# A change to a kernel

A Trainium2 kernel in Tile. Each change is traced through the code before it is run; then its result is given, and at the end why.

## The inputs

The reference program's inputs, by name, type and shape:

~~~text
x: float32 [16, 1024, 64]
adj: int32 [1024, 1024]
L0_gnn_W: float32 [64, 64]
L0_gnn_a: float32 [128, 1]
L1_gnn_w0: float32 [1, 1]
L1_gnn_b0: float32 [1]
L1_gnn_wa: float32 [64]
L1_gnn_ba: float32 [64]
L2_gnn_W: float32 [64, 64]
L2_gnn_a: float32 [128, 1]
L3_gnn_Wh: float32 [4, 64, 64]
L3_gnn_bh: float32 [4, 64]
L3_gnn_Wo: float32 [64, 256]
L3_gnn_bo: float32 [64]
L3_gnn_gamma: float32 [64]
L3_gnn_beta: float32 [64]
~~~

## The kernel

This version passes the check below. Parts that the changes do not touch are left out, as marked.

~~~python
from contextlib import ExitStack
import concourse.bass as bass
import concourse.tile as tile
from concourse import bass_isa, mybir
from concourse.masks import make_identity
from concourse._compat import with_exitstack
F32 = mybir.dt.float32
F32R = mybir.dt.float32r
BF16 = mybir.dt.bfloat16
I32 = mybir.dt.int32
AF = mybir.ActivationFunctionType
ALU = mybir.AluOpType
AX = mybir.AxisListType
P = 128
# ... lines 15 to 46 left out
):
    nc = tc.nc
    B, N, D = x.shape
    C = N // P
    H = L3_Wh.shape[0]
    HD = H * D
    NP = HD // P
    GB = 4
    NG = B // GB
    HALF = N // 2
    CH = C // 2
    const = ctx.enter_context(tc.tile_pool(name="const", bufs=1))
    xpool = ctx.enter_context(tc.tile_pool(name="x", bufs=1))
    small = ctx.enter_context(tc.tile_pool(name="small", bufs=4))
    ep = ctx.enter_context(tc.tile_pool(name="ep", bufs=2))
    ps_s = ctx.enter_context(tc.tile_pool(name="ps_s", bufs=2, space=bass.MemoryType.PSUM))
    ps_t = ctx.enter_context(tc.tile_pool(name="ps_t", bufs=2, space=bass.MemoryType.PSUM))
    ps_a = ctx.enter_context(tc.tile_pool(name="ps_a", bufs=2, space=bass.MemoryType.PSUM))
# ... lines 65 to 72 left out
    ident = const.tile([P, P], F32, tag="ident", name="ident")
# ... lines 74 to 130 left out
    waiting = []
# ... lines 132 to 158 left out
    def gat_layer(pool, b, w, w2, masks, name):
# ... lines 160 to 177 left out
        total = small.tile([P, C], F32, tag="total", name=f"total_{name}_{b}")
        held = {}
# ... lines 180 to 191 left out
        def finish(o):
            rt = small.tile([P, C], F32, tag="rt", name="rt")
# ... lines 194 to 210 left out
    with tc.tile_pool(name="gT", bufs=1) as gtp:
        gT = gtp.tile([P, C, N], F32, tag="gT", name="gT")
        with tc.tile_pool(name="l0m", bufs=1) as l0m, tc.tile_pool(name="stage", bufs=2) as stage, tc.tile_pool(
            name="l0", bufs=2
        ) as l0:
# ... lines 216 to 232 left out
            for b in range(1, B):
                load_x(b)
            for b in range(B):
                gat_layer(l0, b, w, w2, masks0, "l0")
            deg = l1c.tile([P, C], F32, tag="deg", name="deg")
            for c in range(C):
# ... lines 239 to 241 left out
                for h in range(2):
                    pt = ps_t.tile([P, CH, P], F32, tag="t", name="pgT")
                    for j in range(CH):
                        k = h * CH + j
                        nc.tensor.transpose(pt[:, j, :], gr[:, k * P : (k + 1) * P], ident)
                    nc.scalar.copy(gT[:, h * CH : (h + 1) * CH, c * P : (c + 1) * P], pt)
# ... lines 248 to 257 left out
        with tc.tile_pool(name="l1", bufs=1) as l1:
            for g in range(NG):
# ... lines 260 to 305 left out
                for ic in range(C):
                    po = ps_a.tile([P, GB * 2 * D], F32, tag="acc", name=f"po{g}_{ic}")
                    for k in range(C):
                        nc.tensor.matmul(
                            po, gT[:, k, ic * P : (ic + 1) * P],
# ... lines 311 to 314 left out
                    nc.vector.scalar_tensor_tensor(
                        nd.rearrange("p b t d -> p (b t d)"),
                        fs.rearrange("p b t d -> p (b t d)"),
                        empty[:, ic : ic + 1], po, ALU.mult, ALU.add,
                    )
                    r = l1.tile([P, GB, D], F32, tag="r", name="r", bufs=2)
                    nc.vector.reciprocal(r, nd[:, :, 1, :])
# ... lines 322 to 330 left out
    with tc.tile_pool(name="l2", bufs=2) as l2:
        w, w2 = gat_weights(L2_W, L2_a, "l2")
        for b in range(B):
# ... lines 334 to 353 left out
    def heads(b):
        xT = features_on_partitions(l3, b)
        hT = l3.tile([P, NP, N], F32, tag="hT", name=f"hT_{b}")
        for n in range(NP):
            ph = ps_s.tile([P, N], F32, tag="s", name=f"phT_{b}_{n}")
# ... lines 359 to 363 left out
            nc.scalar.copy(hT[:, n, :], ph)
        hv = l3.tile([P, C, HD], F32, tag="hv", name=f"hv_{b}")
        for q in range(2):
            ph = ps_s.tile([P, CH, HD], F32, tag="s", name=f"phv_{b}_{q}")
# ... lines 368 to 375 left out
        held = {}
        def scores(n, ic):
            ss = [ps_s.tile([P, N], F32, tag="s", name="s") for _ in range(2)]
            for h in range(2):
                cols = slice(h * HALF, (h + 1) * HALF)
                for i, s in enumerate(ss):
# ... lines 382 to 386 left out
            if ic % CH == 0:
                held["total", n, ic // CH] = small.tile([P, CH, 2], F32, tag="total2", name="total2")
            total = held["total", n, ic // CH]
            es = []
            for i, s in enumerate(ss):
                e = l3.tile([P, N], F32, tag="e", name="e", bufs=6)
                row_exp(l3, s, masks[ic], e, total[:, ic % CH, i : i + 1])
                es.append(e)
            return es
        def product(n, ic, es):
            if ic % CH == 0:
                held["o"] = ps_a.tile([P, CH, 2, D], F32, tag="acc", name=f"o_{b}_{n}_{ic}")
            o = held["o"]
            for i, e in enumerate(es):
                at = (2 * n + i) * D
                times_values(l3, e, lambda k: hv[:, k, at : at + D], o[:, ic % CH, i, :])
            if ic % CH == CH - 1:
                finish(n, ic // CH, o, held.pop(("total", n, ic // CH)))
        def finish(n, q, o, total):
            rt = small.tile([P, CH, 2], F32, tag="rt2", name="rt2")
            nc.vector.reciprocal(rt, total)
            v = ep.tile([P, CH, 2 * D], F32, tag="v", name="v")
            nc.vector.tensor_tensor(
                v.rearrange("p c (i d) -> p (c i) d", i=2),
                o.rearrange("p c i d -> p (c i) d"),
                bc_last(rt.rearrange("p c i -> p (c i)"), D), ALU.mult,
# ... lines 413 to 419 left out
    def head_out(b):
        z = zs.pop(b)
        zT = l3.tile([P, NP, N], F32, tag="zT", name=f"zT_{b}", bufs=1)
        for n in range(NP):
            for q in range(2):
                pt = ps_t.tile([P, CH, P], F32, tag="t", name="pzT")
                for j in range(CH):
                    nc.tensor.transpose(
                        pt[:, j, :], z[:, q * CH + j, n * P : (n + 1) * P], ident
                    )
                nc.scalar.copy(
# ... lines 431 to 450 left out
        total = small.tile([P, C], F32, tag="total", name=f"total3_{b}")
        held = {}
        def scores(ic):
# ... lines 454 to 460 left out
            row_exp(l3, s, masks[ic], e, total[:, ic : ic + 1])
# ... lines 462 to 468 left out
        def finish(o):
            rt = small.tile([P, C], F32, tag="rt", name="rt")
            nc.vector.reciprocal(rt, total)
            v = ep.tile([P, C, D], F32, tag="v", name="v")
            nc.vector.tensor_tensor(v, o, bc_last(rt, D), ALU.mult)
            nc.vector.tensor_tensor(v, v, bc_mid(bo, C), ALU.add)
            leaky(v, v)
            m = ep.tile([P, C, D], F32, tag="m", name="m")
            res = ep.tile([P, C, D], F32, tag="res", name="res")
# ... lines 478 to 487 left out
    for b in range(1, B):
# ... lines 489 to 491 left out
    head_out(B - 1)
# ... lines 493 to 515 left out
):
    nc = tc.nc
    B, N, D = x.shape
    C = N // P
    H = L3_Wh.shape[0]
    HD = H * D
    NP = HD // P
    GB = 4
    NG = B // GB
    HALF = N // 2
    CH = C // 2
    const = ctx.enter_context(tc.tile_pool(name="const", bufs=1))
    xpool = ctx.enter_context(tc.tile_pool(name="x", bufs=1))
    small = ctx.enter_context(tc.tile_pool(name="small", bufs=4))
    ep = ctx.enter_context(tc.tile_pool(name="ep", bufs=2))
    early = ctx.enter_context(ExitStack())
    ps_t = early.enter_context(tc.tile_pool(name="ps_t", bufs=2, space=bass.MemoryType.PSUM))
    ps_a = early.enter_context(tc.tile_pool(name="ps_a", bufs=2, space=bass.MemoryType.PSUM))
# ... lines 534 to 544 left out
    ident = const.tile([P, P], F32, tag="ident", name="ident")
    make_identity(nc, ident)
    ident16 = const.tile([P, P], BF16, tag="ident16", name="ident16")
    nc.vector.tensor_copy(ident16, ident)
# ... lines 549 to 560 left out
    def transposed(dst, src, rows, cols):
        pt = ps_t.tile([P, HALF], F32, tag="t", name="wt")
        nc.tensor.transpose(pt[:cols, :rows], src, ident[:rows, :rows])
# ... lines 564 to 567 left out
    def catch_up():
        for task in [soon.pop(0) for _ in range(len(soon))]:
            task()
    def two_banks(name):
# ... lines 572 to 574 left out
        return [ps_t.tile([P, HALF], F32, tag="t", name=name) for _ in range(2)]
# ... lines 576 to 578 left out
        return ps_t.tile([P, HALF], F32, tag="t", name=name)
# ... lines 580 to 646 left out
    waiting = []
# ... lines 648 to 658 left out
        tiles = []
# ... lines 660 to 663 left out
    def adjacency(stage, a_sb, c):
# ... lines 665 to 669 left out
        pt = ps_t.tile([P, C, P], BF16, tag="t", name="paT")
        for k in range(C):
            nc.tensor.transpose(pt[:, k, :], gr_v[:, k, :], ident16)
        (nc.scalar.copy if c % 2 else nc.vector.tensor_copy)(aT[:, :, c * P : (c + 1) * P], pt)
    checks = []
    def gat_weights(W, a, name, zero_mean, queue):
# ... lines 676 to 682 stand in the diff
        a_sb = const.tile([D, 2], F32, tag=f"{name}_a", name=f"{name}_a")
        queue.dma_start(a_sb, a.rearrange("(t o) u -> o (t u)", o=D))
        for i in range(2):
            queue.dma_start(wd[i * D : (i + 1) * D, :], W)
        return dict(wd=wd, w1=w1, w4=w4, ind=ind, s12=s12, sums=sums, a=a_sb)
    def gat_setup(w, name, zero_mean):
        wd, w1, w4, ind, a_sb = (w[k] for k in ("wd", "w1", "w4", "ind", "a"))
# ... lines 690 to 693 left out
        def scores():
# ... lines 695 to 700 left out
            nc.vector.memset(ind, 0.0)
            for i in range(2):
                rows = slice(i * D, (i + 1) * D)
                nc.vector.tensor_copy(w4[rows, i : i + 1], wa[rows, 0:1])
                nc.vector.tensor_copy(w4[rows, 2 + i : 3 + i], wa[rows, 1:2])
            if not zero_mean:
# ... lines 707 to 713 stand in the diff
            for i in range(2):
                rows = slice(i * D, (i + 1) * D)
                end = (i + 1) * D - 1
                nc.vector.tensor_scalar(
                    h["less"][rows, rows], ident[rows, rows], ident[rows, end : end + 1], None, ALU.subtract
                )
                nc.vector.tensor_copy(ind[rows, i : i + 1], ident[rows, end : end + 1])
        def project():
# ... lines 722 to 727 left out
                nc.vector.tensor_copy(w_out[rows, i * D : (i + 1) * D], pw[rows, :D])
            nc.vector.tensor_copy(w_out[:, P : P + 2], ind)
            w["out"] = w_out
        return [turn, scores] + [others, project] * zero_mean
    def gat_layer(w, name, zero_mean, own, room=None):
        w1, w4, ind, s12, sums, w_out = (w[k] for k in ("w1", "w4", "ind", "s12", "sums", "out"))
# ... lines 734 to 740 stand in the diff
            if h == 0:
                if room and b == 0:
                    xT[b] = room["xT"]()
                else:
                    t = gp.tile([P, N], F32, tag="xT", name=f"xT_{name}_{b}")
                    xT[b] = [t[:, i * HALF : (i + 1) * HALF] for i in range(2)]
            pt = ps_t.tile([P, CH, P], F32, tag="t", name="pxT")
            for j in range(CH):
                nc.tensor.transpose(pt[:, j, :], x_pair(b, h * CH + j), ident)
            nc.scalar.copy(xT[b][h], pt.rearrange("p j q -> p (j q)"))
# ... lines 751 to 785 left out
        def exps_G(b, h):
            if h == 0:
                G[b] = gp.tile([P, 2, N], F32, tag="G", name=f"G_{name}_{b}")
# ... lines 789 to 792 left out
            exps_G(b, h)
        def prep_v(b):
            p = pq[b - b % 2][0][:, :, b % 2]
            v = gp.tile([P, C, D], F32, tag="vals", name=f"vals_{name}_{b}", bufs=3)
            for c in range(C):
                nc.scalar.activation(v[:, c, :F], xb(b)[:, c, :F], AF.Copy, scale=p[:, c : c + 1])
# ... lines 799 to 809 stand in the diff
                    e, G[b - b % 2][:, b % 2, :], pq[b - b % 2][1][:, k, b % 2 : b % 2 + 1], aT[:, k, :],
                    ALU.max, ALU.mult,
                )
                return e
# ... lines 814 to 821 stand in the diff
                        start=(k == 0), stop=(k == C - 1),
                    )
                if zero_mean:
                    return
                held[k] = e
                for kk in range(k - 3, k + 1) if k % 4 == 3 else ():
                    ee = held.pop(kk)
# ... lines 829 to 847 stand in the diff
                    for j in range(CH):
                        nc.tensor.matmul(
                            o[:, j // 2, j % 2, :], y[:, j * P : (j + 1) * P], w_out, start=True, stop=True
                        )
# ... lines 852 to 860 stand in the diff
                        nc.tensor.matmul(
# ... lines 862 to 881 stand in the diff
                    if zero_mean:
                        for j in range(CH):
                            c = h * CH + j
                            nc.scalar.activation(
                                held["v"][:, c, :], po[:, j // 2, j % 2, :], AF.Copy, scale=rt[:, c : c + 1]
                            )
                        continue
                    nc.vector.tensor_tensor(
                        held["v"][:, h * CH : (h + 1) * CH, :].rearrange("p (t c) d -> p t c d", t=2), po,
                        rt[:, h * CH : (h + 1) * CH].rearrange("p (t c) -> p t c", t=2).unsqueeze(3).to_broadcast(
                            [P, 2, 2, D]
                        ), ALU.mult,
                    )
                held["m"] = ep.tile([P, C, D], F32, tag="m", name="m", bufs=4)
                nc.scalar.activation(held["m"], held["v"], AF.Exp)
            def residual():
                v, m = held["v"], held["m"]
# ... lines 899 to 905 stand in the diff
                for c in range(C):
                    nc.vector.bn_stats(st[:, b % 2 * C + c, :], held["m"][:, c, :])
                if b % 2:
                    pair["end"] = moments(st)
            def root():
                if b % 2:
                    stats[b // 2]["end"][0]()
            def shift():
                if b % 2:
                    stats[b // 2]["n"] = stats[b // 2]["end"][1]()
            def store():
                rows = slice(b % 2 * C, (b % 2 + 1) * C)
                scaled(xb(b), held["m"], [t[:, rows] for t in stats[b // 2]["n"]], range(C))
            ends = [evict, project, divide, residual, norm, root, shift, store]
            if zero_mean:
                ends.insert(3, quotients)
            return unit, product, ends
        slots = {}
        def at(t, k, task):
            slots.setdefault((t, k), []).append(task)
        work = [attention(b) for b in range(B)]
        if zero_mean:
            ends = [(1, 1), (1, 3), (1, 4), (1, 5), (2, 0), (2, 1)]
            ends = [*ends, (2, 1), (2, 1), (4, 0)], [*ends, (2, 3), (2, 5), (3, 4)]
        else:
            ends = (
                [(1, 3), (1, 5), (1, 7), (2, 0), (2, 1), (2, 1), (2, 1), (4, 0)],
# ... lines 933 to 939 stand in the diff
            halves = (range(CH), range(CH, C)) if zero_mean else (range(C), ())
            chain = [
                lambda b=b: prep_x(b, 0), lambda b=b: prep_x(b, 1), *(lambda b=b, c=c: prep_s(b, c) for c in halves),
                lambda b=b: prep_top(b), lambda b=b: prep_p(b), lambda b=b: prep_G(b, 0),
                lambda b=b: prep_G(b, 1), lambda b=b: prep_v(b), lambda b=b: prep_v(b + 1),
            ]
            if zero_mean:
                places = (-2, 0), (-2, 1), (-2, 5), (-2, 6), (-2, 7), (-1, 1), (-1, 4), (-1, 6), (-1, 2), (0, 4)
            else:
                places = (-3, 3), (-3, 3), (-3, 7), (-3, 7), (-2, 1), (-2, 3), (-2, 7), (-1, 3), (-1, 4), (0, 4)
            for task, (t, k) in zip(chain, places):
                if b + t >= 0:
                    at(b + t, k, task)
                elif b:
                    at(0, 0, task)
# ... lines 955 to 958 left out
        def go(extra):
            for (t, k), todo in extra.items():
                for task in todo:
                    at(t, k, task)
            with tc.manual_schedule(engines=in_order):
                for t in range(B + 1):
                    for k in range(C):
                        catch_up()
                        if t < B:
                            unit, product, _ = work[t]
                            e = unit(k)
                            behind(lambda product=product, k=k, e=e: product(k, e), LAG if zero_mean else 2 * LAG)
                        elif t == B and k == 0:
                            drain()
                        if t < B or (t == B and k < own):
                            for task in slots.get((t, k), []):
                                task()
            return [
                task for t in range(B, B + 3) for k in range(C) for task in slots.get((t, k), []) if (t, k) >= (B, own)
# ... lines 978 to 983 left out
    sums = const.tile([P, B, H + 1, C], F32, tag="sums", name="sums")
    bo, gamma, beta = (const.tile([P, D], F32, tag=k, name=k) for k in ("bo", "gamma", "beta"))
    def layer3_weights(pool):
# ... lines 987 to 1005 left out
        def others():
            nc.vector.memset(last, 0.0)
            for i in range(2):
                nc.vector.tensor_scalar(less[:, i, :], ident[:D, :D], ident[:D, D - 1 : D], None, ALU.subtract)
# ... lines 1010 to 1014 left out
        def project():
# ... lines 1016 to 1018 left out
            for n in range(NP):
                for i in range(2):
                    rows = slice(i * D, (i + 1) * D)
                    at = (2 * n + i) * D
                    nc.vector.tensor_copy(wb[rows, n, i * D : (i + 1) * D], pw[rows, at : at + D])
                    nc.vector.tensor_copy(wb[rows, n, P + i : P + i + 1], ident[rows, (i + 1) * D - 1 : (i + 1) * D])
# ... lines 1025 to 1053 left out
    def prep_x(b):
        xT2[b] = l3a.tile([P, N], F32, tag="xT", name=f"xT_{b}", bufs=1)
        pts = two_banks("pxT")
        for c in range(C):
            nc.tensor.transpose(pts[c // CH][:, c % CH * P : (c % CH + 1) * P], x_pair(b, c), ident)
        for h, pt in enumerate(pts):
            nc.scalar.copy(xT2[b][:, h * HALF : (h + 1) * HALF], pt)
    def prep_v(b):
        v = l3a.tile([P, C, D], F32, tag="vals", name=f"vals_{b}")
        nc.scalar.copy(v[:, :, : D - 1], xb(b)[:, :, : D - 1])
        nc.vector.memset(v[:, :, D - 1 : D], 1.0)
        vals[b] = v
    def prep_h(b, n, h):
        pts = two_banks("phT")
        cols = slice(h * HALF, (h + 1) * HALF)
        for i, pt in enumerate(pts):
# ... lines 1070 to 1073 left out
        for i, pt in enumerate(pts):
            if h == 0:
                hTs[b + i, n] = (
                    l3a.tile([P, N], F32, tag="hT", name=f"hT_{b + i}_{n}", bufs=4),
                    l3a.tile([P, N], BF16, tag="hsq", name=f"hsq_{b + i}_{n}", bufs=2),
                )
            nc.scalar.copy(hTs[b + i, n][0][:, cols], pt)
# ... lines 1081 to 1085 left out
    def heads(b, n):
        held = {}
# ... lines 1088 to 1102 left out
        def product(k, h, e):
            if k == 0:
                held[h] = ps_h.tile([P, HALF], F32, tag=f"acc{h * (1 - n)}", name=f"y_{b}_{n}_{h}")
# ... lines 1106 to 1110 left out
            if k == C - 1:
                if h == 0:
                    held["y"] = l3.tile([P, 2, HALF], F32, tag="y", name=f"yT_{b}_{n}", bufs=1)
                nc.scalar.copy(held["y"][:, h, :], held[h])
                if h and not late:
                    rows = dram.tile([2, N], F32, tag="rows", name=f"rows_{b}_{n}")
# ... lines 1117 to 1121 left out
                    nc.sync.dma_start(
                        sums[:, b, 2 * n : 2 * n + 2, :], rows.rearrange("i (p j) -> p i j", j=C)
                    )
        def project_T():
# ... lines 1126 to 1134 left out
            for h in range(2):
                for i in range(2):
                    nc.scalar.copy(zTs[b][part[i], n, h * HALF : (h + 1) * HALF], pt[part[h], i, :])
        def inverse():
            rt = small.tile([P, 2, C], F32, tag="rt3", name="rt3")
            nc.vector.reciprocal(rt, sums[:, b, 2 * n : 2 * n + 2, :])
            rows = dram.tile([2, N], F32, tag="inverse", name=f"inverse_{b}_{n}")
            nc.sync.dma_start(rows.rearrange("i (p j) -> p i j", j=C), rt)
            held["r"] = l3.tile([P, N], F32, tag="r", name=f"r_{b}_{n}", bufs=1)
# ... lines 1144 to 1149 left out
        def project(q):
            if q == 0:
                zs[b] = l3.tile([P, C, P], F32, tag="e", name=f"z_{b}", bufs=11)
            pt = ps_s.tile([P, 2, HALF], F32, tag="s", name="po")
# ... lines 1154 to 1158 left out
            total = sums[:, b, 2 * n : 2 * n + 2, q * CH : (q + 1) * CH]
            nc.vector.tensor_copy(total.rearrange("p i (t c) -> p t c i", t=2), o[:, :, :, P : P + 2])
            rt = small.tile([P, 2, CH], F32, tag="rt3", name="rt3")
            nc.vector.reciprocal(rt, total)
            v = l3.tile([P, CH, P], F32, tag="v3", name="v3", bufs=1)
            for i in range(2):
                cols = slice(i * D, (i + 1) * D)
                nc.vector.tensor_tensor(
                    v[:, :, cols].rearrange("p (t c) d -> p t c d", t=2), o[:, :, :, cols],
                    rt[:, i].rearrange("p (t c) -> p t c", t=2).unsqueeze(3).to_broadcast([P, 2, 2, D]), ALU.mult,
                )
            leaky(zs[b][:, q * CH : (q + 1) * CH, :], v)
        late = b == B - 1 and n == NP - 1
# ... lines 1172 to 1179 left out
    def prep_out(b):
        def z_T():
            pt = ps_s.tile([P, C, P], F32, tag="s", name="pzT")
            for c in range(C):
                nc.tensor.transpose(pt[:, c, :], zs[b][:, c, :], ident)
            nc.scalar.copy(zTs[b][:, NP - 1, :], pt.rearrange("p c q -> p (c q)"))
        def h_2T():
# ... lines 1187 to 1196 left out
            if b == B - 1:
                nc.scalar.activation(sq, pt, AF.Square)
                nc.scalar.copy(hT[:, 0, :], pt)
                return
            nc.scalar.copy(hT[:, 0, :], pt)
# ... lines 1202 to 1207 left out
        def h_2v():
            v = l3.tile([P, C, D], F32, tag="h2v", name=f"h2v_{b}", bufs=1)
            pt = one_bank("ph2v").rearrange("p (c d) -> p c d", c=C)
            for c in range(C):
                nc.tensor.transpose(pt[:, c, :], hTs[b][0][:D, c // CH, c % CH * P : (c % CH + 1) * P], ident[:D, :D])
            nc.scalar.copy(v, pt)
# ... lines 1214 to 1218 left out
    def head_out(b):
        held = {}
# ... lines 1221 to 1232 left out
        def add_up(k, e):
            junk = l3.tile([P, CH, P], F32, tag="v3", name="junk", bufs=1)
            nc.vector.scalar_tensor_tensor(
                junk.rearrange("p c q -> p (c q)").bitcast(BF16), e.rearrange("p i q -> p (i q)"), 1.0, aN[:, k, :],
                ALU.mult, ALU.mult, accum_out=sums[:, b, H, k : k + 1],
            )
        def mask(k, e):
            if b < B - 1:
# ... lines 1241 to 1243 left out
        def product(k, e):
# ... lines 1245 to 1252 left out
            if k == C - 1:
                y = ep.tile([P, HALF], F32, tag="y", name=f"y2T_{b}")
                nc.scalar.copy(y, held["o"])
                held["y"] = y
        def add_all():
# ... lines 1258 to 1265 left out
            nc.scalar.copy(held["u"], t)
        def turned():
            po = two_banks("po2")
            held["po"] = po[0].rearrange("p (j h d) -> p j h d", j=CH, h=2)
            for j in range(CH):
                nc.tensor.transpose(
                    held["po"][:, j].rearrange("p h d -> p (h d)"), held["y"][:, j * P : (j + 1) * P], ident
                )
            held["v"] = ep.tile([P, C, D], F32, tag="v", name="v")
            held["tot"] = po[1][:, : 2 * CH].rearrange("p (j h) -> p j h", h=2)
            return held["v"].rearrange("p (h j) d -> p j h d", h=2)
        def gather():
            v = turned()
            rt = small.tile([P, C], F32, tag="rt4", name="rt4")
            nc.vector.reciprocal(rt, sums[:, b, H, :])
            nc.vector.tensor_tensor(
                v, held["po"], rt.rearrange("p (h j) -> p j h", h=2).unsqueeze(3).to_broadcast([P, CH, 2, D]), ALU.mult
            )
        def last_layer():
            v = turned()
            nc.scalar.copy(v, held["po"])
            leaky(held["v"], held["v"])
        def last_quotient():
# ... lines 1289 to 1295 stand in the diff
            nc.vector.reciprocal(rt, total)
            v = held["v"]
            nc.vector.tensor_tensor(v, v, bc_last(rt, D), ALU.mult)
            held["m"] = ep.tile([P, C, D], F32, tag="m", name="m", bufs=4)
        def statistics(src):
            st = small.tile([P, C, 6], F32, tag="bn2", name="bn2", bufs=2)
# ... lines 1302 to 1314 left out
        def last_norms():
# ... lines 1316 to 1325 left out
            res = ep.tile([P, C, D], F32, tag="m", name="res", bufs=4)
# ... lines 1327 to 1331 left out
        def layer():
# ... lines 1333 to 1335 left out
            held["m"] = ep.tile([P, C, D], F32, tag="m", name="m", bufs=4)
            held["n"] = normalizing(v, held["m"], b >= B - 2)
# ... lines 1338 to 1341 left out
        def residual():
            m = held["m"]
            if b < B - 2:
                nc.vector.tensor_tensor(m, m, bc_mid(beta, C), ALU.add)
            nc.vector.tensor_tensor(m, m, xb(b), ALU.add)
            held["n"] = normalizing(m, held["v"], b >= B - 2)
# ... lines 1348 to 1370 left out
        def rows():
            shift = small.tile([P, C], F32, tag="ln_ve", name="ln_shift")
            nc.vector.tensor_tensor(shift, held["less"], held["rstd"], ALU.mult)
            res = ep.tile([P, C, D], F32, tag="m", name="res", bufs=4)
            scaled(res, held["m"], (held["rstd"], shift), range(C))
            nc.sync.dma_start(out[b].rearrange("(p c) d -> p c d", c=C), res)
        def finish():
            res = ep.tile([P, C, D], F32, tag="m", name="res", bufs=4)
# ... lines 1379 to 1383 left out
        ends = [gather, layer, mean, centre, scale, affine, residual, mean, centre, scale, finish]
        if b == B - 2:
            ends[7:] = squares, power, rows
        if b == B - 1:
            ends = [add_all, last_layer, last_quotient, last_norms]
        return units, ends
# ... lines 1390 to 1410 left out
    def prep_l1(g, q):
        h = {}
        x = xg[g][:, :, 2 * q : 2 * q + 2, :].rearrange("p c b d -> p c (b d)")
        def size():
            h["t"] = l1["pool"].tile([P, C, P], F32, tag="t", name=f"t{g}_{q}")
# ... lines 1416 to 1418 left out
        def above():
            h["f"] = l1["pool"].tile([P, C, P], F32, tag="f", name=f"f{g}_{q}")
# ... lines 1421 to 1425 left out
        def turn():
            h["pf"] = l1["psum"]("pf")
            for c in range(C):
                nc.tensor.transpose(h["pf"][:, c, :], h["f"][:, c, :], ident)
# ... lines 1430 to 1437 left out
        def back():
# ... lines 1439 to 1443 left out
            for c in range(C):
                nc.tensor.transpose(pe[:, c, :], t[:, c, :], ident)
            hi, lo = his[g][:, :, q, 1, :], los[g][:, :, q, 1, :]
            nc.scalar.copy(hi, pe)
            nc.vector.tensor_tensor(h["f"], h["f"], pe, ALU.mult)
            nc.vector.tensor_tensor(lo, pe, hi.bitcast(F32), ALU.subtract)
        def weighted():
            hi, lo = his[g][:, :, q, 0, :], los[g][:, :, q, 0, :]
            nc.scalar.copy(hi, h["f"])
# ... lines 1453 to 1456 left out
    w_0 = gat_weights(L0_W, L0_a, "l0", False, nc.scalar)
    for task in gat_setup(w_0, "l0", False):
        task()
    with tc.tile_pool(name="ps_g", bufs=1, space=bass.MemoryType.PSUM, reuse_waits="tile") as ps_g, tc.tile_pool(
        name="ps_u", bufs=2, space=bass.MemoryType.PSUM, reuse_waits="tile"
    ) as ps_u, tc.tile_pool(name="gat0", bufs=2, reuse_waits="tile") as gp:
        later = {}
        def first(ahead):
            with tc.tile_pool(name="stage", bufs=2, reuse_waits="tile") as stage:
# ... lines 1466 to 1470 left out
                later["tasks", "w3"] = layer3_weights(gp)
                layer1_weights()
                for b in range(4, B):
# ... lines 1474 to 1480 left out
            l1["pool"] = l1_pools.enter_context(
                tc.tile_pool(name="l1a", bufs=2, side="right", reuse_waits="tile")
            )
        l1_pools = ExitStack()
        l1["psum"] = lambda name: ps_g.tile([P, 2, HALF], F32, tag="g", name=name).rearrange(
            "p i (c q) -> p (i c) q", q=P
        )
# ... lines 1488 to 1494 stand in the diff
            places = (t, 0), (t, 2), (t, 4), (t, 6), (t + 2, 2), (t + 2, 7), (t + 3, 5)
            for place, task in zip(places, todo):
                extra.setdefault(place, []).append(task)
        ahead, go = gat_layer(w_0, "l0", False, 5)
        first(ahead)
        ending = go(extra)
    l2_ahead, l2_go = gat_layer(later["w2"], "l2", True, 6, room=dict(
        xT=lambda: [ep.tile([P, C, D], F32, tag="v", name="xT").rearrange("p c d -> p (c d)") for _ in range(2)],
# ... lines 1503 to 1506 left out
    with tc.tile_pool(name="l1", bufs=2, reuse_waits="tile") as pool:
# ... lines 1508 to 1510 left out
        def product_l1(g, ic):
            po = ps_a.tile([P, 2, 2, P], F32, tag="acc", name=f"po{g}_{ic}")
            for k in range(C):
                for e in (his[g], los[g]):
                    nc.tensor.matmul(
                        po.rearrange("p q k f -> p (q k f)"), aR[:, k, ic * P : (ic + 1) * P],
# ... lines 1517 to 1519 left out
            return po
        def average(g, ic, po, st):
            r = pool.tile([P, 2, P], F32, tag="r1", name="r1", bufs=2)
            nc.scalar.activation(r, po[:, :, 1, :], AF.Ln)
            nc.scalar.activation(r, r, AF.Exp, scale=-1.0)
            t = pool.tile([P, 2, P], F32, tag="t1", name="t1", bufs=1)
            nc.vector.tensor_tensor(t, po[:, :, 1, :], r, ALU.mult)
            nc.vector.scalar_tensor_tensor(r, t, 2.0, r, ALU.subtract, ALU.mult)
            nc.vector.tensor_tensor(t, po[:, :, 0, :], r, ALU.mult)
# ... lines 1529 to 1534 left out
        for i, task in enumerate([l1_tasks[q][-2 + i] for q in range(2) for i in range(2)]):
            for k in range(2 * i, 2 * i + 2):
                (nc.scalar.copy if k % 2 else nc.vector.tensor_copy)(aR[:, k, :], aT[:, k, :])
            task()
        last = ending[1:]
        for g in range(NG):
            ahead = [[] for _ in range(C)]
            for q in range(2 if g + 1 < NG else 0):
                for ic, task in zip((q, q, q, q, q + 1, q + 2, q + 2, q + 4, q + 5), prep_l1(g + 1, q)):
                    ahead[ic].append(task)
            if g + 1 == NG:
                for ic, task in zip((1, 2, 3, 3, 4, 5, 6, 6), l2_ahead):
                    ahead[ic].append(task)
            st = pool.tile([P, C * GB, 6], F32, tag="st1", name=f"st{g}")
            for ic in range(C):
                po = product_l1(g, ic)
                average(g, ic, po, st)
# ... lines 1552 to 1563 left out
    slots, mids = {}, {}
    work = [[heads(b, n) for n in range(NP)] for b in range(B)]
    outs = [(prep_out(b), head_out(b)) for b in range(B)]
    E = B - 1
    def at(b, j, task, where=slots):
        where.setdefault((b, j), []).append(task)
    for c in range(C):
        convert = {}
        at(0, c, lambda c=c, convert=convert: convert.update(go=nodes_adj(c)))
        at((c + 1) // BURSTS, (c + 1) % BURSTS, lambda convert=convert: convert["go"]())
    for b in range(B):
        z_T, h_2T, h_2v, swap, biased = outs[b][0]
        chain = [*work[b][0][1], *work[b][1][1], h_2T, lambda b=b: shift_of(b, hTs[b][1]), h_2v]
        if b == E:
            chain = [*work[b][0][1], work[b][1][1][0]]
        ends = outs[b][1][1]
        places = [(5, mids), (5, mids), (5, slots), (9, mids), (9, mids), (9, slots), (10, mids), (11, mids), (12, mids)]
        places += [(18, mids), *((j, slots) for j in (18, 19, 19, 20, 22, 24, 24, 24, 25, 28))]
        if b == E - 2:
            places[9:] = [(17, mids), *((j, slots) for j in (17, 17, 18, 18, 20, 20, 21, 22, 22, 24))]
        elif b == E - 1:
            ends = []
        elif b == E:
            places[3], ends = (7, mids), []
        for task, (j, where) in zip(chain + ends, places):
            t = min(j // BURSTS, E - b)
            at(b + t, j - t * BURSTS, task, where)
    z_T, h_2T, h_2v, swap, biased = outs[E][0]
    gather, layer, mean, centre, scale, affine, residual, squares, power, rows = outs[E - 1][1][1]
    for task in (
        gather, work[E][1][1][1], layer, z_T, mean, centre, h_2T, lambda: shift_of(E, hTs[E][1]), swap, h_2v, scale,
        lambda: look(known[:3]), biased,
    ):
        at(E, BURSTS - 1, task)
    add_all, last_layer, last_quotient, last_norms = outs[E][1][1]
    for task in (
        affine, residual, squares, lambda: look(known[3:]), power, add_all, last_layer, last_quotient, rows, last_norms,
    ):
        at(E, BURSTS, task)
    for b in (E - 1, E):
        at(E, 2, lambda b=b: nc.vector.tensor_tensor(xb(b), xb(b), bc_mid(beta, C), ALU.add))
    ahead = []
    for b in range(0, B, 2):
        for t, j, task, where in (
            (-1, 3, lambda b=b: prep_x(b), mids),
            (-1, 4, lambda b=b: prep_h(b, 0, 0), mids), (-1, 4, lambda b=b: prep_sq(b, 0, 0), mids),
            (-1, 5, lambda b=b: prep_h(b, 0, 1), mids), (-1, 5, lambda b=b: prep_sq(b, 0, 1), mids),
            (-1, 6, lambda b=b: prep_v(b), slots),
            (-1, 6, lambda b=b: shift_of((b, 0), hTs[b, 0][1]), mids),
# ... lines 1613 to 1618 left out
        ):
            if b + t < 0:
                ahead.append(task)
            else:
                at(b + t, j, task, where)
    gat = ExitStack()
    gp = gat.enter_context(tc.tile_pool(name="gat2", bufs=2, reuse_waits="tile"))
    for task in l2_ahead[8:]:
        task()
    l1_psum.close()
    with tc.tile_pool(name="ps_g", bufs=1, space=bass.MemoryType.PSUM, reuse_waits="tile") as ps_g, tc.tile_pool(
        name="ps_p", bufs=1, space=bass.MemoryType.PSUM, reuse_waits="tile"
    ) as ps_p:
        places = [(15, j) for j in (0, 1, 2, 3, 4, 5, 6, 7)]
        extra = {p: [task] for p, task in zip(places, ahead)}
        for p, task in zip(((0, 0), (0, 1), (0, 3), (0, 7), (1, 3), (1, 7)), last):
            extra.setdefault(p, []).append(task)
        ending = l2_go(extra)
    gat.close()
    for j, task in enumerate(ending):
        at(0, j, task)
# ... lines 1640 to 1650 left out
        for task in where.get((b, j), []):
            task()
    plan = []
    for b in range(B):
        units = work[b][0][0] + work[b][1][0]
        outer = outs[b - 1][1][0] if b else []
        for j in range(BURSTS):
            n = 5 if j < 4 else 3
            burst, units = units[:n], units[n:]
            if j >= 4:
                for i, unit in enumerate(outer[2 * (j - 4) : 2 * (j - 3)]):
# ... lines 1662 to 1664 left out
    def run(plan):
        for b, j, burst in plan:
# ... lines 1667 to 1672 left out
            made = [(product, mask(e)) for (_, mask, product), e in made]
# ... lines 1674 to 1679 left out
    def check(i, ap, op, bound):
        t = small.tile([P, B * (H + 1) * C], F32, tag="ok", name="ok", bufs=1)[:, : ap.shape[1]]
# ... lines 1682 to 1689 left out
    all_sums = sums.rearrange("p b h c -> p (b h c)")
    known.append((all_sums[:, : B * (H + 1) * C - C], ALU.is_ge, LEAST_SUM))
# ... lines 1692 to 1697 left out
    check(len(known), sums[:, E, H, :], ALU.is_ge, LEAST_SUM)
# ... lines 1699 to 1701 left out
    nc.tensor.transpose(pl[:1, :P], least, ident)
# ... lines 1703 to 1705 left out
def kernel_body(tc, *args):
    nc = tc.nc
    with tc.tile_pool(name="flag", bufs=1) as fp:
# ... lines 1709 to 1719 left out
def kernel(**inputs):
# ... lines 1721 to 1731 left out
    for i, (shape, dtype) in enumerate(_OUTS):
# ... lines 1733 to 1739 left out
~~~

## The check

Each version is built for the chip and then run in the instruction-level simulator with its race detector on. The run must end, and the outputs must be finite and agree with the reference within bounds. A version can fail by a data race, a semaphore race, a deadlock, NaN or inf, wrong values, a read of memory that it has not written, or a refusal by the build. The simulator fills memory that was never written with NaN and refuses most reads of bytes that still belong to an earlier tile. Tile gives a tile its slot at its first write; tiles of one tag take their slots in the order in which the code first writes them, while other ready work may be reordered; a deadlock over slots is found when the kernel is built.

## Change 1, to the kernel above

~~~diff
--- before.py
+++ after.py
@@ -676,7 +676,7 @@
         wd = const.tile([P, D], F32, tag=f"{name}_wd", name=f"{name}_wd")
         w1 = const.tile([P, P], F32, tag=f"{name}_w1", name=f"{name}_w1")
         w4 = const.tile([P, 4], F32, tag=f"{name}_w4", name=f"{name}_w4")
-        ind = const.tile([P, 2], F32, tag=f"{name}_ind", name=f"{name}_ind")
+        ind = const.tile([P, 2 if zero_mean else 4], F32, tag=f"{name}_ind", name=f"{name}_ind")
         s12 = const.tile([P, B // 2, C, 4], F32, tag=f"{name}_s", name=f"{name}_s")
         sums = const.tile([P, B, C], F32, tag=f"{name}_sums", name=f"{name}_sums")
         checks.append((s12, sums))
@@ -707,7 +707,9 @@
                 w["out"] = wd
                 for r in range(4):
                     rows = slice(r * 32, (r + 1) * 32)
-                    nc.vector.tensor_copy(ind[rows, r % 2 : r % 2 + 1], ident[rows, r * 32 : r * 32 + 1])
+                    nc.vector.tensor_copy(
+                        ind[rows].rearrange("p (u h) -> p h u", h=2)[:, r % 2, :], ident[rows, r * 32 : r * 32 + 2]
+                    )
         def others():
             h["less"] = const.tile([P, P], F32, tag=f"{name}_less", name=f"{name}_less")
             nc.vector.tensor_copy(h["less"], ident)
@@ -734,7 +736,7 @@
         F = D - 1 if zero_mean else D
         xT, G, pgs, pq, vals, only, stats = {}, {}, {}, {}, {}, {}, {}
         if not zero_mean:
-            ring = [gp.tile([P, C, 32], F32, tag=f"only{r}", name=f"only{r}", bufs=1) for r in range(3)]
+            ring = [gp.tile([P, C, 32], F32, tag=f"only{r}", name=f"only{r}", bufs=1) for r in range(4)]
             for t in ring:
                 nc.gpsimd.memset(t, 0.0)
         def prep_x(b, h):
@@ -799,11 +801,14 @@
             if zero_mean:
                 nc.scalar.copy(v[:, :, F], p)
             else:
-                only[b] = ring[b % 3]
-                nc.scalar.copy(only[b][:, :, 0], p)
+                only[b] = ring[b % 4]
+                nc.scalar.copy(only[b][:, :, b % 2], p)
             vals[b] = v
         def attention(b):
             held = {}
+            pair = stats.setdefault(b // 2, {})
+            joint = not zero_mean and b < B - 2
+            begins, closes = b % 2 == 0 or not joint, b % 2 == 1 or not joint
             def unit(k):
                 e = gp.tile([P, N], F32, tag="e", name="e", bufs=7 if zero_mean else 10)
                 nc.vector.scalar_tensor_tensor(
@@ -814,8 +819,8 @@
             def product(k, e):
                 if k == 0:
                     held["y"] = ps_a.tile([P, HALF], F32, tag="acc", name=f"y_{name}_{b}")
-                    if not zero_mean:
-                        held["t"] = ps_u.tile([P, HALF], F32, tag="u", name=f"u_{name}_{b}")
+                    if begins and not zero_mean:
+                        pair["t"] = ps_u.tile([P, HALF], F32, tag="u", name=f"u_{name}_{b}")
                 for h in range(2):
                     nc.tensor.matmul(
                         held["y"][h * D : (h + 1) * D, :], vals[b][:, k, :], e[:, h * HALF : (h + 1) * HALF],
@@ -829,19 +834,19 @@
                     for h in range(2):
                         r = kk % 2 * 2 + h
                         nc.tensor.matmul(
-                            held["t"][r * 32 : (r + 1) * 32, :], only[b][:, kk, :],
-                            ee[:, h * HALF : (h + 1) * HALF], start=(kk < 2), stop=(kk >= C - 2),
+                            pair["t"][r * 32 : (r + 1) * 32, :], only[b][:, kk, :],
+                            ee[:, h * HALF : (h + 1) * HALF], start=begins and kk < 2, stop=closes and kk >= C - 2,
                         )
             def evict():
                 y = ep.tile([P, HALF], F32, tag="y", name=f"yT_{name}_{b}")
                 nc.scalar.copy(y, held["y"])
-                t = y
-                if not zero_mean:
+                held["s"] = y
+                if closes and not zero_mean:
                     t = gp.tile([P, HALF], F32, tag="ysum", name=f"ysum_{name}_{b}")
-                    nc.scalar.copy(t, held["t"])
-                held["s"] = (y, t)
+                    nc.scalar.copy(t, pair["t"])
+                    pair["ysum"] = t
             def project():
-                y, t = held["s"]
+                y = held["s"]
                 if zero_mean:
                     pt = ps_p.tile([P, 2, HALF], F32, tag="p", name="po")
                     o = pt[:, :, : 2 * (P + 2)].rearrange("p t (c f) -> p t c f", c=2)
@@ -852,9 +857,16 @@
                     held["p"] = [o[:, :, :, h * D : (h + 1) * D] for h in range(2)], o[:, :, :, P : P + 2]
                     return
                 pos = [ps_t.tile([P, HALF], F32, tag="t", name="po") for _ in range(2)]
-                tot = pos[0][:, CH * D : CH * D + 2 * CH].rearrange("p (j h) -> p j h", h=2)
-                for j in range(CH):
-                    nc.tensor.matmul(tot[:, j, :], t[:, j * P : (j + 1) * P], ind, start=True, stop=True)
+                if begins:
+                    n = 4 if joint else 2
+                    at = 0 if joint else b % 2 * 2
+                    tot = pos[0][:, CH * D : CH * D + n * CH].rearrange("p (j f) -> p j f", f=n)
+                    for j in range(CH):
+                        nc.tensor.matmul(
+                            tot[:, j, :], pair["ysum"][:, j * P : (j + 1) * P], ind[:, at : at + n],
+                            start=True, stop=True,
+                        )
+                    pair["tot"] = tot
                 for j in range(CH):
                     for h, po in enumerate(pos):
                         rows = slice(h * D, (h + 1) * D)
@@ -862,20 +874,28 @@
                             po[:, j * D : (j + 1) * D], y[rows, j * P : (j + 1) * P], w_out[rows, :],
                             start=True, stop=True,
                         )
-                held["p"] = (
-                    [po[:, : CH * D].rearrange("p (t c d) -> p t c d", t=2, d=D) for po in pos],
-                    tot.rearrange("p (t c) h -> p t c h", t=2),
-                )
+                held["p"] = [po[:, : CH * D].rearrange("p (t c d) -> p t c d", t=2, d=D) for po in pos], None
             def divide():
                 pos, tot = held["p"]
+                held["v"] = ep.tile([P, C, D], F32, tag="v", name="v")
+                if not zero_mean:
+                    if begins:
+                        n = 2 if joint else 1
+                        total = sums[:, b : b + n, :]
+                        nc.vector.tensor_scalar(
+                            total.rearrange("p u (h j) -> p u h j", h=2),
+                            pair["tot"].rearrange("p j (u h) -> p u h j", h=2), 1e-30, None, ALU.max,
+                        )
+                        pair["r"] = small.tile([P, n, C], F32, tag="rt0", name="rt")
+                        nc.vector.reciprocal(pair["r"], total)
+                    held["r"] = pair["r"][:, b % 2 if joint else 0, :]
+                    quotients()
+                    return
                 total = sums[:, b, :]
                 nc.vector.tensor_scalar(total.rearrange("p (h t c) -> p t c h", h=2, t=2), tot, 1e-30, None, ALU.max)
                 rt = small.tile([P, C], F32, tag="rt", name="rt")
                 nc.vector.reciprocal(rt, total)
-                held["v"] = ep.tile([P, C, D], F32, tag="v", name="v")
                 held["r"] = rt
-                if not zero_mean:
-                    quotients()
             def quotients():
                 pos, rt = held["p"][0], held["r"]
                 for h, po in enumerate(pos):
@@ -899,7 +919,6 @@
                 nc.vector.scalar_tensor_tensor(v, v, 0.0, xb(b), ALU.max, ALU.add)
                 nc.vector.scalar_tensor_tensor(m, m, 1.0, v, ALU.min, ALU.add)
             def norm():
-                pair = stats.setdefault(b // 2, {})
                 if b % 2 == 0:
                     pair["st"] = small.tile([P, 2 * C, 6], F32, tag="bn", name="bn")
                 st = pair["st"]
@@ -933,7 +952,10 @@
                 [(1, 3), (1, 7), (2, 1), (2, 2), (2, 3), (2, 5), (2, 7), (3, 4)],
             )
         for b in range(B):
-            for task, (t, k) in zip(work[b][2], ends[b % 2]):
+            places = ends[b % 2]
+            if not zero_mean and b % 2 == 0 and b < B - 2:
+                places = [(1, 3), (2, 5), (2, 7), (3, 0), (3, 1), (3, 1), (3, 1), (4, 0)]
+            for task, (t, k) in zip(work[b][2], places):
                 at(b + t, k, task)
         ahead = []
         for b in range(0, B, 2):
@@ -1289,7 +1311,7 @@
             total = sums[:, b, H, :]
             for j in range(CH):
                 nc.tensor.matmul(
-                    held["tot"][:, j, :], held["u"][:, j * P : (j + 1) * P], w_0["ind"], start=True, stop=True
+                    held["tot"][:, j, :], held["u"][:, j * P : (j + 1) * P], w_0["ind"][:, :2], start=True, stop=True
                 )
             nc.vector.tensor_copy(total.rearrange("p (h j) -> p j h", h=2), held["tot"])
             rt = small.tile([P, C], F32, tag="rt4", name="rt4")
@@ -1488,7 +1510,7 @@
         l1_tasks = [prep_l1(0, q) for q in range(2)]
         extra = {}
         for t, k in ((2, "w2"), (4, "w3")):
-            for i, n in enumerate((2, 3, 4, 5)):
+            for i, n in enumerate((1, 2, 3, 4)):
                 extra[t, n] = [lambda k=k, i=i: later["tasks", k][i]()]
         for q, todo in enumerate(l1_tasks):
             t = 7 + 2 * q
~~~

### Trace

1. The diff in order.
 - `ind` grows from 2 to 4 columns for the layer without `zero_mean`.
 - The setup copy writes a `[32, 2]` block per quadrant.
 - The `only` ring grows from 3 to 4 tiles, and `only[b]` uses column `b % 2`.
 - `attention` gains `pair`, `joint`, `begins` and `closes`.
 - The PSUM tile of tag `u` becomes `pair["t"]`, shared by two batches.
 - `evict`, `project` and `divide` do the totals once per joint pair. There is a new tag `rt0`.
 - `norm` takes `pair` from its closure.
 - Even joint batches get new `places`.
 - `last_quotient` slices `ind[:, :2]`.
 - The weight tasks move from k = 2..5 to k = 1..4.

2. Is the new `ind` right? In `(u h)` with h=2, column = 2u+h. For quadrant r the copy writes columns r%2 and 2+r%2 from `ident[rows, r*32 : r*32 + 2]`. Row 32r therefore has 1 at column r%2, and row 32r+1 has 1 at column 2+r%2. The memset of the whole tile stands before it. Input and output are both `[32, 2]` in SBUF and legal for VectorE. Columns 0:2 select row 32r and columns 2:4 select row 32r+1. `last_quotient` with `[:, :2]` gets the same values as the old two-column tile.

3. Do the stationary columns match? `only[b]` is `[P, C, 32]`, and column f becomes PSUM row 32r+f. Batch 0 uses ring 0, column 0; batch 1 uses ring 1, column 1; batch 4 uses ring 0, column 0 again. Since 4 is even, a ring tile always sees the same parity, so its other 31 columns keep the memset's zero. With r = kk%2*2+h, r%2 is h, matching `ind`. The columns hold.

4. Does accumulation over two batches survive the bits? Batch b even: kk=0 starts r=0,1 and kk=1 starts r=2,3, each in its own 32-partition quadrant. The Trainium skill's PSUM page says that a starting matmul clears the bank only on the quadrants it writes, so no quadrant clears another. kk=2..7 add. Batch b+1 has `begins` False, so all its matmuls add; batch b's columns add zero to rows 32r+1 and batch b+1's add zero to rows 32r. All 32 rows of every quadrant are written, so `ysum` has no unwritten row. The tile has its own bank. Good.

5. Is `pair["t"]` overwritten too early? Taking B=16 (an example consistent with `(15, j)`), a joint pair creates it once, at the even batch's product 0; the next pair has another dict and the other of the two slots. The last pair, 14 and 15, is not joint: both create `pair["t"]` in the same dict. `evict(14)` runs in slot (15, 3). Product (15, k=0) is issued through `behind(..., 2 * LAG)`, and neither `behind` nor `LAG` is printed. `evict(14)` needs product (14, 7), so a delay of d steps must satisfy (14,7)+d ≤ (15,3), giving d ≤ 4. With d=4, product (15, 0) comes at (15, 4), after the evict; with d ≤ 3 it would replace the handle first, and `evict(14)` would read the wrong tile. The other layer evicts at (1, 1) with `LAG`, which bounds LAG by 2. Both bounds are met exactly by LAG=2, and ten `e` buffers suit a lag of four plus four held. The deciding lines are left out; the printed places favour d=4.

6. Order of Python values, pair (0, 1).
 - `evict(0)` at (1,3) keeps `y`.
 - `evict(1)` at (1+1,3) = (2,3) writes `pair["ysum"]`.
 - `project(0)` at (2,5) reads it and sets `pair["tot"]`.
 - `divide(0)` at (2,7) sets `pair["r"]`.
 - `project(1)` at (2,7) follows, as b=0 is entered into the slot before b=1.
 - `divide(1)` at (3,1) reads `pair["r"][:, 1, :]`.
 - `norm(0)` at (3,1) makes `pair["st"]`; `norm(1)` at (3,3) reads it.
 - `root` at (3,5), `shift` at (3,7), `store(0)` at (4,0), `store(1)` at (4,4).
 Each value is set before its use. Pair (12, 13): project 14,5; 14,7; divide 14,7; 15,1; both before `evict(14)`'s project at (15,5).

7. Slots, with possible deadlock.
 - `y` (ep, 2): y0 at (1,3), y1 at (2,3), y2 at (3,3) takes y0's slot; its last reader `project(0)` was at (2,5). Good.
 - `v` (2): (2,7), (3,1), then (4,7). Good.
 - `m` (4): at most two or three live.
 - `ysum` (2): one per joint pair, and one each for 14 and 15.
 - `t` (ps_t, 2): `project(0)` holds both from (2,5) to (2,7). Who else writes tag `t` between? `prep_x` for even b from 4 on falls at odd t, k=3. The weight tasks would have fallen at (2,5) and (4,5); the move to k=1..4 clears that. `prep_top` and `prep_p` come at even t, k=1 and 3. In slot (2,7) `divide(0)` stands before `project(1)`, and the chain's `prep_G` after them. `prep_l1` uses `ps_g`. No waiting cycle arises.

8. Do the moved weight tasks find their inputs? `later["tasks", k]` is called at run time inside `go`, after `first(ahead)` sets the w3 entry; (2,1) is still inside `go`. The w2 entry lies in left-out lines, but those run before `go` as well. One step earlier changes no producer.

9. Shapes. Joint `tot` takes columns 256 to 272 of a 512-column bank; non-joint takes 256 to 264. `ind[:, at : at + n]` is 0:4 for joint, 0:2 for b=14, 2:4 for b=15, whose `only` column is 1, i.e. row 32r+1. The `tensor_scalar` output is `[P, n, 2, 4]` and its input the same after rearrange, one PSUM input, fp32. Position h*4+j agrees with the old h, t, c order. Starting `tot` matmuls clear bits beside `po`, but each is a single complete matmul, so no partial sum is lost. `pair["r"][:, i, :]` is `[P, C]`, as `quotients` slices it.

10. Names and space. In `project`, `at` is a local integer and the scheduling function `at` is not called there. `norm` only reads `pair`. The `zero_mean` branch of `divide` still sets `held["r"]` and `held["v"]`. Growth is 1 KiB for the fourth ring tile and some hundreds of bytes for `rt0` over four buffers. The total cannot be formed from the printed lines.

11. Does the list returned by `go` change? Batches 14 and 15 keep their places, and `store(12)` falls at (16,0), inside the loop. The tail beyond (B, 5) is unchanged.

12. Weighing. The riskiest new access is `evict(14)` reading `pair["t"]`, which batch 15 rebinds. It is closed only by a delay of exactly four steps, which the tight evict places imply. Most of the remaining places close by printed lines, with a small space risk. The forecast is a pass.

Verdict before the run: it passes the check (chance of passing: 82 in 100).

### Result

The version passed the check. It also gave the right result on a Trainium2 chip.

## Why change 1 passed

A near version deadlocked:

~~~text
DeadlockException: Deadlock detected!
Tile l2_pw_672 (needed by I-673, InstMatmult from kernel.py::725) is waiting for a slot of tag 't' of pool 'ps_t' (bufs=2); all of that tag's slots are held by po_658, po_659.
If the tiles on a line above must be live at the same time, raise bufs= for their tag or give some of them another tag.
  line 1757, in kernel: with _tile.TileContext(nc) as tc:
~~~

From that version to this one:

~~~diff
--- before.py
+++ after.py
@@ -1511,5 +1511,5 @@
         extra = {}
         for t, k in ((2, "w2"), (4, "w3")):
-            for i, n in enumerate((2, 3, 4, 5)):
+            for i, n in enumerate((1, 2, 3, 4)):
                 extra[t, n] = [lambda k=k, i=i: later["tasks", k][i]()]
         for q, todo in enumerate(l1_tasks):
~~~

The likeliest place to break is tag `t` of `ps_t`, which has two slots. `project` takes both: `pos = [ps_t.tile([P, HALF], F32, tag="t", name="po") for _ in range(2)]`. They stay held until `quotients` reads them in `divide`. The change moves batch 0's `project` from (1, 5) to (2, 5) and its `divide` from (1, 7) to (2, 7).

In the near version, `(2, 3, 4, 5)` puts the fourth w2 task also at (2, 5). `go` appends it after `project(0)`, so it asks for a third slot while both are held. The message names this: `l2_pw_672` waits for tag `t`, held by `po_658` and `po_659`. The cycle likely closes on VectorE: the task's `tensor_copy` out of `pw` stands ahead of `divide(0)` in the manual order, and that `divide` must free the slots.

With `(1, 2, 3, 4)` the task runs at (2, 4), before the po tiles exist. The w3 tasks, at (4, 1) to (4, 4), likewise precede `project(2)` at (4, 5).

The original kernel could use k = 5, because its po tiles were live only at (1, 5) to (1, 7), (2, 7) to (3, 1), (3, 5) to (3, 7), and so on. The deciding rule, slots per tag, comes from the message and the code.

The trace in hindsight. The forecast was right. Step 7 decided it: it has `project(0)` holding both slots "from (2,5) to (2,7)", finds the weight tasks at (2, 5) and (4, 5), and credits the move, as the near version's message confirms. Step 12 ranks the `pair["t"]` rebinding above this place; no run shown tests that one by itself. Step 5 rests on the unprinted `LAG` and `behind`, and on a B of 16 taken as an example. Step 8 rests on left-out lines for the w2 entry. Step 10 left the space total open. The pass settles these doubts: batch 14's sums come out right, the w2 tasks find their entry, and the kernel fits.

To carry over. When a change delays the task that takes all slots of a tag in a manually ordered schedule, list every other task placed between that take and its release, and check that none takes the same tag, including side tasks added to the same step.
